# A change to a kernel

A Trainium2 kernel in raw Bass. Each change is traced through the code before it is run; then its result is given, and at the end why.

## The inputs

The reference program's inputs, by name, type and shape:

~~~text
x: float32 [128, 32, 512]
itok_B_0_15: int32 [128]
itok_B_3_7: int32 [128]
itok_B_2_6: int32 [128]
itok_B_0_7: int32 [128]
itok_B_2182_4065: int32 [128]
_lenS: int32 [128]
L0_cond_weights: float32 [16, 32, 32]
L1_cond_A: float32 [8, 512, 16]
L1_cond_B: float32 [8, 16, 512]
L2_cond_W_gate: float32 [1376, 512]
L2_cond_W_up: float32 [1376, 512]
L2_cond_W_down: float32 [512, 1376]
L2_cond_A_gate: float32 [1, 16, 16, 512]
L2_cond_B_gate: float32 [1, 16, 1376, 16]
L2_cond_A_up: float32 [1, 16, 16, 512]
L2_cond_B_up: float32 [1, 16, 1376, 16]
L2_cond_A_down: float32 [1, 16, 16, 1376]
L2_cond_B_down: float32 [1, 16, 512, 16]
L3_cond_W_sess: float32 [8, 32, 64]
L3_cond_b_sess: float32 [8, 64]
L3_cond_W2: float32 [64, 32]
L3_cond_b2: float32 [32]
~~~

## The kernel

This version passes the check below. Parts that the changes do not touch are left out, as marked.

~~~python
BATCH, CH, T = 128, 32, 512
P = 128
NBG = P // CH
G = BATCH // NBG
KH = T // P
F = 1376
FC = -(-F // P)
FLAST = F - (FC - 1) * P
RK = 16
NA1, NA2, NS = 8, 16, 8
HID = 64
BLOCKS = [(0, 512), (512, 512), (1024, F - 1024)]
BROW = 2 * F + T
AGU, AGD = 2 * KH * RK, FC * RK
FQ = 16
FP = F // FQ
def build(nc, bass, mybir, x, c0, c1, c2, c3, seqlen, chans, W0, A1, B1, Wg, Wu, Wd, Ag, Bg, Au, Bu,
          Ad, Bd, W3, b3, W2, b2, out):
    from contextlib import ExitStack
    F32, R32, I32, I16 = mybir.dt.float32, mybir.dt.float32r, mybir.dt.int32, mybir.dt.int16
    ALU, ACT = mybir.AluOpType, mybir.ActivationFunctionType
    ctx = ExitStack()
    with ctx:
        ctx.enter_context(nc.allow_non_contiguous_dma(reason="small tables, once"))
        def sb(name, shape, dt):
            return ctx.enter_context(nc.sbuf_tensor(name, shape, dt))
        def sem(name):
            return ctx.enter_context(nc.semaphore(name))
# ... lines 29 to 42 stand in the diff
        w0i = sb("w0i", [P, P], F32)
# ... lines 44 to 54 stand in the diff
        x2h, x2l = sb("x2h", [P, T], R32), sb("x2l", [P, T], R32)
# ... lines 56 to 76 stand in the diff
                n = 4
                for s in shape[1:]:
                    n *= s
# ... lines 80 to 83 left out
        st = at(at_w)
# ... lines 85 to 92 left out
        tab2 = st("tab2", [P, NA2, AGU + AGD], F32)
        tab1 = st("tab1", [P, NA1, KH * RK], F32)
        pbg = st("pbg", [FP, FQ, NA2, RK], F32)
# ... lines 96 to 101 stand in the diff
        pbd = st("pbd", [P, KH, NA2, RK], F32)
        pb1 = st("pb1", [P, KH, NA1, RK], F32)
        nwd = at(at_work)("nwd", [P, KH, F], F32)
# ... lines 105 to 107 left out
        scr_b2 = nc.dram_tensor("scr_b2", [NA2, 2, RK, BROW], F32, kind="Internal").ap()
        bank = [ctx.enter_context(nc.psum_tensor(f"bank{i}", [P, 512], F32)) for i in range(8)]
        GATE = [bank[0], bank[2], bank[0]]
# ... lines 111 to 130 stand in the diff
        s_dn = [sem(f"s_dn{j}") for j in range(3)]
# ... lines 132 to 138 stand in the diff
        s_atl = [sem(f"s_atl{j}") for j in range(3)]
        s_x3r, s_x3h, s_x3l = sem("s_x3r"), sem("s_x3h"), sem("s_x3l")
        s_gelu = [sem(f"s_gelu{j}") for j in range(2)]
        s_gh = [sem(f"s_gh{j}") for j in range(2)]
        s_gl = [sem(f"s_gl{j}") for j in range(2)]
        s_f1, s_f2, s_f3 = sem("s_f1"), sem("s_f2"), sem("s_f3")
        def seen(eng, s, count):
            if not (isinstance(count, int) and count == 0):
                eng.wait_ge(s, count)
        ring_src = {"bg1": (bg1, 0, 512), "bgd": (bgd, 0, 512)}
        for j, (f0, n) in enumerate(BLOCKS):
            ring_src[f"gate{j}"] = (bgu, f0, n)
# ... lines 151 to 166 stand in the diff
            return src[:, o:o + n], ringh[:, i, 0:n], ringl[:, i, 0:n]
        def ring_loaded(eng, u, g):
            if u == "bg1":
                eng.wait_ge(d_bg1, 64 * (g + 2))
            elif u == "bgd":
                eng.wait_ge(d_bgd, 64 * (g + 1))
            else:
                eng.wait_ge(d_bgu, 64 * (g + 1))
# ... lines 175 to 181 left out
        def weight_out(w, low):
            src = bank[w % 8]
            if w < 24:
                t, k, j = w // 12, (w % 12) // 3, w % 3
                f0, n = BLOCKS[j]
# ... lines 187 to 206 stand in the diff
        @block.sync
        def _(sp):
            for i, c in enumerate((c0, c1, c2, c3)):
                sp.dma_start(idx[i:i + 1, :], c.rearrange("(o b) -> o b", o=1)).then_inc(d_small, 16)
# ... lines 211 to 214 left out
            sp.dma_start(nbd[:], Bd[0].rearrange("a (p q) r -> p a (q r)", q=KH)).then_inc(d_bn, 16)
            sp.dma_start(nb1[:], A1.rearrange("a (p q) r -> p a (q r)", q=KH)).then_inc(d_bn, 16)
# ... lines 217 to 307 left out
            sp.wait_ge(d_out, 16 * G)
        @block.gpsimd
        def _(pool):
            nc.gpsimd.memset(w0raw[:], 0.0).then_inc(s_zero, 1)
            nc.gpsimd.memset(w3raw[:], 0.0).then_inc(s_zero, 1)
            nc.gpsimd.memset(w2raw[:], 0.0).then_inc(s_zero, 1)
            nc.gpsimd.iota(pidx[:, 0:1], pattern=[[0, 1]], base=0, channel_multiplier=1).then_inc(s_iota, 1)
            nc.gpsimd.iota(iota_t[:], pattern=[[1, T]], base=0, channel_multiplier=0).then_inc(s_iota, 1)
            nc.gpsimd.memset(ident[:], 0.0).then_inc(s_ident, 1)
# ... lines 317 to 327 stand in the diff
            pool.wait_ge(s_zero, 3)
            pool.wait_ge(s_ident, 2)
            def low(dst, src, high, s):
                nc.gpsimd.tensor_tensor(dst, src, f(high), ALU.subtract).then_inc(s, 1)
            def ring_low(u, g):
                ring_loaded(pool, u, g)
                pool.wait_ge(s_rh[u], ring_count(u, g))
                src, h, l = ring_views(u)
                low(l, src, h, s_rl[u])
# ... lines 337 to 339 left out
            def w0_low(n):
                pool.wait_ge(d_w0, 64 * (n + 1))
                seen(pool, s_w0l, n)
                nc.gpsimd.tensor_tensor(w0i[:], w0raw[:], ident[:], ALU.add).then_inc(s_w0i, 1)
                pool.wait_ge(s_w0i, n + 1)
                pool.wait_ge(s_w0h, n + 1)
                low(w0l[:], w0i[:], w0h[:], s_w0l)
            def gathered_low(dst, raw, s_high, s_low, n):
                pool.wait_ge(s_high, n + 1)
# ... lines 349 to 354 stand in the diff
            ring_low("bg1", -1)
            gathered_low(agu, agur, s_aguh, s_agul, 0)
            def step(g, prev, nxt):
# ... lines 358 to 365 stand in the diff
                    gathered_low(ag1, ag1r, s_ag1h, s_ag1l, g + 1)
                ring_low("gate2", g)
                ring_low("up2", g)
# ... lines 369 to 374 stand in the diff
        def _(act):
            act.wait_ge(s_zero, 3)
            for half in range(2):
                q = slice(HID * half, HID * half + HID)
                act.dma_start(w2raw[q, HID + CH * half:HID + CH * half + CH], W2).then_inc(d_small, 16)
                act.dma_start(b3t[q, :], b3.rearrange("a h -> h a")).then_inc(d_small, 16)
            for b in range(NBG):
                act.dma_start(b2col[CH * b:CH * b + CH, :], b2.rearrange("(s o) -> s o", o=1)).then_inc(d_small, 16)
# ... lines 383 to 386 left out
            for u in range(11):
# ... lines 388 to 392 left out
                elif u < 5:
                    which, s = (u - 1) // 2, (u - 1) % 2
                    dst = tab2[:, 8 * s:8 * s + 8, which * KH * RK:(which + 1) * KH * RK]
                    last = nc.scalar.copy(dst.rearrange("p a (k r) -> p k a r", r=RK),
                                          src[:].rearrange("p (k a r) -> p k a r", k=KH, r=RK))
                else:
# ... lines 399 to 402 left out
                    last = nc.scalar.copy(dst.rearrange("p a (k r) -> p k a r", r=RK),
                                          src[:, 0:full * P].rearrange("p (k a r) -> p k a r", k=full, r=RK))
                    if j == 2:
                        c = FC - 1
# ... lines 407 to 412 stand in the diff
                if w == 0:
# ... lines 414 to 421 stand in the diff
                ring_loaded(act, u, g)
                ring_free(act, u, g)
                src, h, _ = ring_views(u)
                copy(h, src, s_rh[u])
# ... lines 426 to 435 left out
                copy(w0h[:], w0i[:], s_w0h)
            def gathered_high(dst, raw, d, used, s, n):
                act.wait_ge(d, 64 * (n + 1))
# ... lines 439 to 470 stand in the diff
                act.wait_ge(s_tr[j], g + 1)
                if j == 2:
                    act.wait_ge(s_dn[0], g + 1)
# ... lines 474 to 495 left out
            def last_layer_b(g):
                act.wait_ge(s_o, g + 1)
                act.wait_ge(s_gl[0], g + 1)
                nc.scalar.activation(graw[:, 0, :], M[:], ACT.Identity, bias=b2col[:, 0:1]).then_inc(s_f1, 1)
            def w3_high(g):
                act.wait_ge(d_w3, 64 * (g + 1))
# ... lines 502 to 547 stand in the diff
        def _(dve):
            chain = [0]
            def link(ins):
                chain[0] += 1
                ins.then_inc(s_chain, 1)
                dve.wait_ge(s_chain, chain[0])
            link(nc.vector.memset(tab2[FLAST:P, :, AGU + AGD - RK:AGU + AGD], 0.0))
            link(nc.vector.memset(mask[:], 0.0))
            for b in range(NBG):
                q = slice(CH * b, CH * b + CH)
# ... lines 558 to 570 stand in the diff
                dve.wait_ge(s_tb, u + 1)
                src = bank[u % 4]
                if u < 16:
                    t, s, q = u // 8, (u // 4) % 2, u % 4
                    dst = rows2[:, s, t * F:(t + 1) * F].rearrange("p (m q i) -> p q i m", q=4, i=4)[:, q]
                    last = nc.vector.tensor_copy(dst, src[:, 0:4 * FP].rearrange("p (i m) -> p i m", i=4))
                elif u < 18:
                    dst = rows2[:, u - 16, 2 * F:BROW].rearrange("p (m i) -> p i m", i=KH)
                    last = nc.vector.tensor_copy(dst, src[:].rearrange("p (i m) -> p i m", i=KH))
                else:
                    last = nc.vector.tensor_copy(rows1[:].rearrange("p (m i) -> p i m", i=KH),
# ... lines 582 to 589 left out
            for half in range(2):
                q = slice(HID * half, HID * half + HID)
                which = bci[q, :].rearrange("p (g s b) -> p b g s", s=2, b=2)[:, half]
                for a in range(NS):
                    dst = btmp[q] if a else meta[q, :, 2:4]
                    link(nc.vector.tensor_scalar(dst, which, float(a), b3t[q, a:a + 1], ALU.is_equal, ALU.mult))
# ... lines 596 to 667 stand in the diff
                    nc.vector.tensor_tensor(atl[:, 0, 0:2 * P], TP[:, 0:2 * P], f(ath[:, 0, 0:2 * P]), ALU.subtract)
                    low(atl[0:FLAST, 0, 2 * P:3 * P], TP[0:FLAST, 2 * P:3 * P], ath[0:FLAST, 0, 2 * P:3 * P], s_atl[j])
                else:
                    low(atl[:, j, :], TP[:], ath[:, j, :], s_atl[j])
# ... lines 672 to 675 left out
            def finish(g):
                dve.wait_ge(s_f1, g + 1)
                nc.vector.scalar_tensor_tensor(out=graw[:, 1, :], in0=iota_t[:], scalar=cols[:, 1:2], in1=graw[:, 0, :],
                                               op0=ALU.is_lt, op1=ALU.mult).then_inc(s_f2, 1)
                dve.wait_ge(s_f2, g + 1)
                nc.vector.tensor_tensor(x3raw[:], x3raw[:], graw[:, 1, :], ALU.add).then_inc(s_f3, 1)
            def next_cols(g):
# ... lines 683 to 689 stand in the diff
                mul(1, g)
                act_low(0, g)
# ... lines 692 to 722 stand in the diff
        def _(pe):
            pe.wait_ge(s_ident, 2)
            def tr(dst, src, n):
                return nc.tensor.transpose(dst, src, ident[0:n, 0:n])
            def b_unit(u):
                if u == 0:
                    pe.wait_ge(s_perm, 4)
# ... lines 730 to 732 left out
                for i in range(4):
                    if u < 16:
                        t, s, q = u // 8, (u // 4) % 2, u % 4
                        src = (pbg, pbu)[t][:, 4 * q + i, 8 * s:8 * s + 8, :].rearrange("p a r -> p (a r)")
                        last = tr(dst[:, i * FP:(i + 1) * FP], src, FP)
# ... lines 738 to 765 left out
            for w in range(35):
# ... lines 767 to 771 left out
                if w < 24:
                    t, k, j = w // 12, (w % 12) // 3, w % 3
                    for c in range(4 * j, min(FC, 4 * j + 4)):
                        m = min(P, F - c * P)
                        o = (c - 4 * j) * P
                        last = tr(dst[:, o:o + m], (nwg, nwu)[t][0:m, c, k * P:(k + 1) * P], m)
                else:
                    c = w - 24
                    m = min(P, F - c * P)
                    for k in range(KH):
                        last = tr(dst[0:m, k * P:(k + 1) * P], nwd[:, k, c * P:c * P + m], P)
                last.then_inc(s_tw, 1)
            def passes(dst, sh, sl, mh, ml, first, last_):
# ... lines 785 to 850 stand in the diff
                    pe.wait_ge(s_atl[j - 1], g + 1)
                else:
# ... lines 853 to 887 stand in the diff
                for half in range(2):
                    passes(HB[half][:], chunk(w3h, half), chunk(w3l, half), xsh[:], xsl[:], True, True) \
                        .then_inc(s_h[half], 1)
            def layer3_b(g):
                for half in range(2):
                    pe.wait_ge(s_gl[half], g + 1)
                    o = HID * (1 - half)
                    last = passes(M[:], w2h[:, o:o + P], w2l[:, o:o + P], gh[:, half, :], gl[:, half, :], half == 0, half == 1)
# ... lines 896 to 938 stand in the diff
        "L0_cond_weights", "L1_cond_A", "L1_cond_B", "L2_cond_W_gate", "L2_cond_W_up", "L2_cond_W_down",
        "L2_cond_A_gate", "L2_cond_B_gate", "L2_cond_A_up", "L2_cond_B_up", "L2_cond_A_down",
        "L2_cond_B_down", "L3_cond_W_sess", "L3_cond_b_sess", "L3_cond_W2", "L3_cond_b2"]
def kernel(**inputs):
# ... lines 943 to 949 left out
    for name in _INS:
        a = _np.ascontiguousarray(inputs[name])
        arrays[f"in_{name}_dram"] = a
        args.append(nc.dram_tensor(f"in_{name}_dram", a.shape, _mybir.dt.from_np(a.dtype), kind="ExternalInput").ap())
# ... lines 954 to 957 left out
~~~

## The check

Each version is built for the chip and then run in the instruction-level simulator with its race detector on. The run must end, and the outputs must be finite and agree with the reference within bounds. A version can fail by a data race, a semaphore race, a deadlock, NaN or inf, wrong values, a read of memory that it has not written, or a refusal by the build. The simulator fills memory that was never written with NaN and refuses most reads of bytes that still belong to an earlier tile. The race detector takes semaphore waits and drains, with what follows from them, as order. Queue order serves between TensorE's matmuls and transposes, except in the row-tile case below; on another engine it does not order a compute instruction's write after an earlier compute instruction's read, whatever the distance. It also counts as data races, when nothing orders them, two engines on one PSUM bank and 32-partition quadrant, reads included; two matmuls from different row tiles of one tiling mode into one bank and quadrant; and two Pool instructions in which different Q7 cores both read or both write the same 16 partitions, the cores being counted from each operand's start partition. A wait on an engine's compute instruction covers its earlier compute instructions. Most reads of SBUF or PSUM bytes last written under another tensor's name are refused, padding included.

## Change 1, to the kernel above

~~~diff
--- before.py
+++ after.py
@@ -29,14 +29,13 @@
         def f(ap):
             return ap.bitcast(F32)
         ident = sb("ident", [P, P], F32)
-        ident_r = sb("ident_r", [P, P], R32)
         mask = sb("mask", [P, P], F32)
-        both = sb("both", [P, P], F32)
         pidx = sb("pidx", [P, 4], I32)
         colf = sb("colf", [P, 4], F32)
         iota_t = sb("iota_t", [P, T], I16)
         meta = sb("meta", [P, G, 4], F32)
         cols = sb("cols", [P, 4], F32)
+        scrap = sb("scrap", [P, 1], F32)
         b2col = sb("b2col", [P, 1], F32)
         idx = sb("idx", [4, BATCH], I32)
         w0raw = sb("w0raw", [P, P], F32)
@@ -44,11 +43,10 @@
         w0h, w0l = sb("w0h", [P, P], R32), sb("w0l", [P, P], R32)
         w3raw = sb("w3raw", [P, NBG * HID], F32)
         w3h, w3l = sb("w3h", [P, NBG * HID], R32), sb("w3l", [P, NBG * HID], R32)
-        w2raw = sb("w2raw", [P, 192], F32)
         w2h, w2l = sb("w2h", [P, 192], R32), sb("w2l", [P, 192], R32)
         at_w = nc.sbuf_base
         wguh, wgul = (sb(n, [P, KH, 2 * F], R32) for n in ("wguh", "wgul"))
-        wdh, wdl = (sb(n, [P, FC, T], R32) for n in ("wdh", "wdl"))
+        wdh, wdl = sb("wdh", [P, FC, T + P], R32), sb("wdl", [P, FC, T], R32)
         at_work = nc.sbuf_base
         xraw = sb("xraw", [P, T], F32)
         xsh, xsl = sb("xsh", [P, T], R32), sb("xsl", [P, T], R32)
@@ -56,21 +54,24 @@
         x3raw = sb("x3raw", [P, T], F32)
         ag1r, ag1 = sb("ag1r", [P, NBG, KH * RK], F32), sb("ag1", [P, KH, P], R32)
         agur, agu = sb("agur", [P, NBG, AGU], F32), sb("agu", [P, 2 * KH, P], R32)
-        agdr, agd = sb("agdr", [P, NBG, AGD], F32), sb("agd", [P, FC, P], R32)
+        agdr, agd = sb("agdr", [P, NBG, AGD], F32), wdh[:, :, T:T + P]
         bg1 = sb("bg1", [P, T], F32)
         bgu = sb("bgu", [P, 2 * F], F32)
         bgd = sb("bgd", [P, T], F32)
         ringh, ringl = (sb(n, [P, 2, 512], R32) for n in ("ringh", "ringl"))
-        tma, tmb = sb("tma", [P, P], F32), sb("tmb", [P, P], F32)
-        tm = {"t1": tma, "td": tmb, "tg": tma, "tu": tmb}
-        tms = sb("tms", [P, P], F32)
-        hh = sb("hh", [P, P], R32)
-        ts = {c: sb(f"ts_{c}", [P, P], R32) for c in ("t1", "tg", "tu", "td")}
-        sil, act_ = sb("sil", [P, 512], F32), sb("act_", [P, 512], F32)
+        tm = sb("tm", [P, 2 * P], F32)
+        tsum_x, tsum_gu = sb("tsum_x", [P, P], F32), sb("tsum_gu", [P, 2 * P], F32)
+        tsum = {"t1": tsum_x, "td": tsum_x, "gu": tsum_gu}
+        hh, tms = sb("hh", [P, 2 * P], R32), sb("tms", [P, 2 * P], F32)
+        ts_x, ts_gu = sb("ts_x", [P, P], R32), sb("ts_gu", [P, 2 * P], R32)
+        ts = {"t1": ts_x, "td": ts_x, "gu": ts_gu}
+        sil = sb("sil", [P, 512], F32)
         ath, atl = (sb(n, [P, 2, 512], R32) for n in ("ath", "atl"))
+        x2row = sb("x2row", [P, T], F32)
         graw = sb("graw", [P, 2, T], F32)
         gh, gl = (sb(n, [P, 2, T], R32) for n in ("gh", "gl"))
         x1h, x1l = gh[:, 1, :], gl[:, 1, :]
+        x1row = graw[:, 1, :]
         def at(place):
             here = [place]
             def alloc(name, shape, dt):
@@ -96,6 +97,7 @@
         bci, bcc, bcs = (st(n, [P, BATCH], I32) for n in ("bci", "bcc", "bcs"))
         b3t = st("b3t", [P, NS], F32)
         btmp = st("btmp", [P, G, 2], F32)
+        w2raw = st("w2raw", [P, 192], F32)
         st = at(at_work)
         nwg, nwu = (st(n, [P, FC, T], F32) for n in ("nwg", "nwu"))
         pbu = st("pbu", [FP, FQ, NA2, RK], F32)
@@ -111,20 +113,25 @@
         UP = [bank[1], bank[3], bank[1]]
         X, TP, D, M = bank[4], bank[5], bank[6], bank[7]
         HB = [D, TP]
+        R, C = bank[2], bank[3]
+        HALF = T // 2
+        COEF = {"t1": C[:, 0:P], "td": M[:, HALF:HALF + P], "gu": C[:, 0:2 * P]}
+        TURNED = {"t1": C[:, P:2 * P], "td": TP[:, 0:P], "gu": C[:, 2 * P:4 * P]}
         d_small, d_bn, d_an, d_wn = sem("d_small"), sem("d_bn"), sem("d_an"), sem("d_wn")
         d_scr = sem("d_scr")
         d_x, d_w0, d_ag1, d_bg1, d_agu = (sem(f"d_{n}") for n in ("x", "w0", "ag1", "bg1", "agu"))
         d_bgu, d_agd, d_bgd, d_w3, d_out = (sem(f"d_{n}") for n in ("bgu", "agd", "bgd", "w3", "out"))
         s_zero, s_iota, s_ident, s_chain, s_const = (sem(f"s_{n}") for n in ("zero", "iota", "ident", "chain", "const"))
         s_tb, s_eb, s_ta, s_ea, s_tw, s_wh, s_wl = (sem(f"s_{n}") for n in ("tb", "eb", "ta", "ea", "tw", "wh", "wl"))
-        s_w2h, s_perm, s_two = sem("s_w2h"), sem("s_perm"), sem("s_two")
+        s_w2h, s_perm = sem("s_w2h"), sem("s_perm")
         s_xh, s_xl, s_w0i, s_w0h, s_w0l = (sem(f"s_{n}") for n in ("xh", "xl", "w0i", "w0h", "w0l"))
         s_ag1h, s_ag1l, s_aguh, s_agul, s_agdh, s_agdl = (sem(f"s_{n}") for n in ("ag1h", "ag1l", "aguh", "agul", "agdh", "agdl"))
         s_w3h, s_w3l, s_meta = sem("s_w3h"), sem("s_w3l"), sem("s_meta")
-        RING = ["gate0", "up0", "gate1", "up1", "gate2", "up2", "bg1", "bgd"]
+        RING = ["bgd", "gate0", "up0", "gate1", "up1", "gate2", "up2", "bg1"]
         s_rh = {u: sem(f"s_rh_{u}") for u in RING}
         s_rl = {u: sem(f"s_rl_{u}") for u in RING}
-        s_l0, s_l1a, s_l1b, s_ag, s_au = (sem(f"s_{n}") for n in ("l0", "l1a", "l1b", "ag", "au"))
+        s_l0, s_l1a, s_l1b, s_ga = (sem(f"s_{n}") for n in ("l0", "l1a", "l1b", "ga"))
+        s_x1r, s_tx1, s_x2r, s_tx2, s_pre = (sem(f"s_{n}") for n in ("x1r", "tx1", "x2r", "tx2", "pre"))
         s_gate = [sem(f"s_gate{j}") for j in range(3)]
         s_up = [sem(f"s_up{j}") for j in range(3)]
         s_tr = [sem(f"s_tr{j}") for j in range(3)]
@@ -132,7 +139,8 @@
         s_ad, s_x3, s_o = sem("s_ad"), sem("s_x3"), sem("s_o")
         s_h = [sem(f"s_h{j}") for j in range(2)]
         s_x1h, s_x1l, s_x2h, s_x2l = (sem(f"s_{n}") for n in ("x1h", "x1l", "x2h", "x2l"))
-        s_tm, s_sum, s_hh, s_tms, s_ts = ({c: sem(f"s_{n}_{c}") for c in ts} for n in ("tm", "sum", "hh", "tms", "ts"))
+        s_tm, s_sum, s_tt, s_hh, s_tms, s_ts = ({c: sem(f"s_{n}_{c}") for c in ts}
+                                                for n in ("tm", "sum", "tt", "hh", "tms", "ts"))
         s_sil = [sem(f"s_sil{j}") for j in range(3)]
         s_mul = [sem(f"s_mul{j}") for j in range(3)]
         s_ath = [sem(f"s_ath{j}") for j in range(3)]
@@ -151,16 +159,17 @@
             ring_src[f"up{j}"] = (bgu, F + f0, n)
         def ring_free(eng, u, g):
             i = RING.index(u)
-            if u == "gate0":
+            if u == "bgd":
+                eng.wait_ge(s_up[2], g + 1)
+            elif u == "gate0":
                 eng.wait_ge(s_l1b, g + 1)
             elif u == "up0":
                 seen(eng, s_x3, g)
             elif u == "bg1":
                 seen(eng, s_gate[2], g + 1)
-            elif u == "bgd":
-                eng.wait_ge(s_up[2], g + 1)
             else:
-                eng.wait_ge((s_gate, s_up)[i % 2][i // 2 - 1], g + 1)
+                j = int(u[-1])
+                eng.wait_ge((s_gate if u.startswith("gate") else s_up)[j - 1], g + 1)
         def ring_views(u):
             src, o, n = ring_src[u]
             i = RING.index(u) % 2
@@ -187,20 +196,17 @@
                 return (wguh, wgul)[low][:, k, t * F + f0:t * F + f0 + n], src[:, 0:n]
             c = w - 24
             n = P if c < FC - 1 else FLAST
-            return (wdh, wdl)[low][0:n, c, :], src[0:n, :]
+            return (wdh, wdl)[low][0:n, c, 0:T], src[0:n, :]
         def parts(split):
             v = split[:].rearrange("p k (b c r) -> p c k b r", b=NBG, c=2)
             return v[:, 0], v[:, 1]
-        SUM = {"t1": GATE[1], "td": M, "tg": GATE[1], "tu": UP[1]}
         def stack_before(eng, c, n, alone=False):
             if c == "t1":
-                seen(eng, s_ts["tu"], n)
+                seen(eng, s_ts["gu"], n)
             elif c == "td":
-                eng.wait_ge(s_ts["tu"], n + 1) if alone else eng.wait_ge(s_ts["t1"], n + 2)
-            elif c == "tg":
+                eng.wait_ge(s_ts["gu"], n + 1) if alone else eng.wait_ge(s_ts["t1"], n + 2)
+            else:
                 eng.wait_ge(s_ts["t1"], 1) if alone else eng.wait_ge(s_ts["td"], n)
-            else:
-                eng.wait_ge(s_ts["tg"], n + 1)
         x_rows = x.rearrange("b c t -> (b c) t")
         out_rows = out.rearrange("b c t -> (b c) t")
         block = ctx.enter_context(nc.Block())
@@ -317,11 +323,6 @@
             pool.wait_ge(s_ident, 1)
             nc.gpsimd.affine_select(out=ident[:], in_=ident[:], compare_op=ALU.not_equal, fill=1.0, base=0,
                                     pattern=[[-1, P]], channel_multiplier=1).then_inc(s_ident, 1)
-            nc.gpsimd.memset(both[:], 0.0).then_inc(s_two, 1)
-            for i, shift in enumerate((0, RK, -RK)):
-                pool.wait_ge(s_two, i + 1)
-                nc.gpsimd.affine_select(out=both[:], in_=both[:], compare_op=ALU.not_equal, fill=1.0, base=shift,
-                                        pattern=[[-1, P]], channel_multiplier=1).then_inc(s_two, 1)
             pool.wait_ge(d_bn, 96)
             nc.gpsimd.tensor_copy(pbd[:].rearrange("p q a r -> p a q r"), nbd[:].rearrange("p a (q r) -> p a q r", r=RK)).then_inc(s_perm, 1)
             nc.gpsimd.tensor_copy(pb1[:].rearrange("p q a r -> p a q r"), nb1[:].rearrange("p a (q r) -> p a q r", r=RK)).then_inc(s_perm, 1)
@@ -349,6 +350,10 @@
                 high, lo = parts(dst)
                 nc.gpsimd.tensor_tensor(lo, raw[:].rearrange("p b (k r) -> p k b r", r=RK), f(high),
                                         ALU.subtract).then_inc(s_low, 1)
+            def keep_x2(g):
+                seen(pool, d_out, 16 * g if isinstance(g, int) else g * 16)
+                pool.wait_ge(s_x2r, g + 1)
+                nc.gpsimd.tensor_copy(x3raw[:], x2row[:]).then_inc(s_pre, 1)
             x_low(0)
             w0_low(0)
             gathered_low(ag1, ag1r, s_ag1h, s_ag1l, 0)
@@ -358,8 +363,8 @@
                 ring_low("gate0", g)
                 ring_low("up0", g)
                 ring_low("gate1", g)
+                ring_low("up1", g)
                 gathered_low(agd, agdr, s_agdh, s_agdl, g)
-                ring_low("up1", g)
                 if nxt:
                     x_low(g + 1)
                     w0_low(g + 1)
@@ -369,6 +374,7 @@
                 if nxt:
                     ring_low("bg1", g)
                     gathered_low(agu, agur, s_aguh, s_agul, g + 1)
+                keep_x2(g)
                 ring_low("bgd", g)
             loop(pool, step)
         @block.scalar
@@ -407,6 +413,8 @@
                         last = nc.scalar.copy(tab2[0:FLAST, 8 * s:8 * s + 8, AGU + c * RK:AGU + (c + 1) * RK],
                                               src[0:FLAST, 2 * P:3 * P].rearrange("p (a r) -> p a r", r=RK))
                 last.then_inc(s_ea, 1)
+            act.wait_ge(d_small, 16 * 15)
+            nc.scalar.copy(w2h[:], w2raw[:]).then_inc(s_w2h, 1)
             act.wait_ge(d_scr, 128)
             for w in range(35):
                 act.wait_ge(s_tw, w + 1)
@@ -414,8 +422,6 @@
                     act.wait_ge(s_const, 1)
                 dst, src = weight_out(w, 0)
                 nc.scalar.copy(dst, src).then_inc(s_wh, 1)
-            act.wait_ge(d_small, 16 * 15)
-            nc.scalar.copy(w2h[:], w2raw[:]).then_inc(s_w2h, 1)
             def copy(dst, src, s):
                 nc.scalar.activation(dst, src, ACT.Copy).then_inc(s, 1)
             def ring_high(u, g):
@@ -439,32 +445,32 @@
                 seen(act, used, n)
                 copy(parts(dst)[0], raw[:].rearrange("p b (k r) -> p k b r", r=RK), s)
             def stack_high(c, k, alone=False):
-                act.wait_ge(s_sum[c], k + 1)
+                act.wait_ge(s_tt[c], k + 1)
                 stack_before(act, c, k, alone)
-                copy(hh[:], SUM[c][:, P:2 * P], s_hh[c])
-            def prepare_high(n):
-                act.wait_ge(s_l0, n + 1)
-                seen(act, s_l1a, n)
+                n = ts[c].shape[1]
+                copy(hh[:, 0:n], TURNED[c], s_hh[c])
+            def x1_high(n):
+                act.wait_ge(s_tx1, n + 1)
                 copy(x1h, X[:], s_x1h)
+            def x2_high(n):
+                act.wait_ge(s_tx2, n + 1)
+                copy(x2h[:], X[:], s_x2h)
             x_high(0)
             w0_high(0)
             gathered_high(ag1, ag1r, d_ag1, s_l1a, s_ag1h, 0)
             ring_loaded(act, "bg1", -1)
             _src, _h, _ = ring_views("bg1")
             copy(_h, _src, s_rh["bg1"])
-            gathered_high(agu, agur, d_agu, s_au, s_aguh, 0)
-            prepare_high(0)
+            gathered_high(agu, agur, d_agu, s_ga, s_aguh, 0)
+            x1_high(0)
             stack_high("t1", 0)
-            act.wait_ge(s_l1b, 1)
-            copy(x2h[:], X[:], s_x2h)
-            stack_high("tg", 0, True)
-            stack_high("tu", 0)
+            x2_high(0)
             def silu(j, g):
                 act.wait_ge(s_gate[j], g + 1)
                 if j:
-                    act.wait_ge(s_mul[j - 1], g + 1)
-                else:
-                    seen(act, s_mul[2], g)
+                    act.wait_ge(s_tr[j - 1], g + 1)
+                else:
+                    seen(act, s_tr[2], g)
                 n = BLOCKS[j][1]
                 nc.scalar.activation(sil[:, 0:n], GATE[j][:, 0:n], ACT.Silu).then_inc(s_sil[j], 1)
             def act_high(j, g):
@@ -502,46 +508,50 @@
                 act.wait_ge(s_meta, g + 1)
                 seen(act, s_h[1], g)
                 nc.scalar.activation(w3h[:], w3raw[:], ACT.Copy, scale=cols[:, 0:1]).then_inc(s_w3h, 1)
+            def x3_high(g, last):
+                act.wait_ge(s_x3r, g + 1)
+                act.wait_ge(s_l0, g + 1 if last else g + 2)
+                copy(xsh[:], x3raw[:], s_x3h)
             def step(g, prev, nxt):
                 ring_high("gate0", g)
+                stack_high("gu", g, not prev)
                 ring_high("up0", g)
+                if prev:
+                    x3_high(g - 1, False)
                 silu(0, g)
                 ring_high("gate1", g)
-                gathered_high(agd, agdr, d_agd, s_ad, s_agdh, g)
+                ring_high("up1", g)
                 if prev:
                     last_layer_a(g - 1)
-                ring_high("up1", g)
+                    nc.scalar.activation(scrap[:], colf[:, 0:1], ACT.Silu)
+                gathered_high(agd, agdr, d_agd, s_ad, s_agdh, g)
                 if nxt:
                     x_high(g + 1)
                     w0_high(g + 1)
                     gathered_high(ag1, ag1r, d_ag1, s_l1a, s_ag1h, g + 1)
-                silu(1, g)
                 ring_high("gate2", g)
                 ring_high("up2", g)
+                silu(1, g)
                 act_high(0, g)
                 if prev:
                     last_layer_b(g - 1)
                 silu(2, g)
                 if nxt:
                     ring_high("bg1", g)
-                    gathered_high(agu, agur, d_agu, s_au, s_aguh, g + 1)
-                    prepare_high(g + 1)
+                    gathered_high(agu, agur, d_agu, s_ga, s_aguh, g + 1)
                 act_high(1, g)
+                if nxt:
+                    x1_high(g + 1)
+                w3_high(g)
                 ring_high("bgd", g)
-                w3_high(g)
                 if nxt:
                     stack_high("t1", g + 1)
                 act_high(2, g)
                 if nxt:
-                    act.wait_ge(s_l1b, g + 2)
-                    copy(x2h[:], X[:], s_x2h)
+                    x2_high(g + 1)
                 stack_high("td", g, not nxt)
-                if nxt:
-                    stack_high("tg", g + 1)
-                    stack_high("tu", g + 1)
-                act.wait_ge(s_x3r, g + 1)
-                copy(xsh[:], x3raw[:], s_x3h)
             loop(act, step)
+            x3_high(G - 1, True)
             last_layer_a(G - 1)
             last_layer_b(G - 1)
         @block.vector
@@ -558,13 +568,10 @@
                 link(nc.vector.memset(mask[q, q], 1.0))
             dve.wait_ge(s_iota, 2)
             dve.wait_ge(s_ident, 2)
-            link(nc.vector.tensor_copy(ident_r[:], ident[:]))
             link(nc.vector.tensor_scalar(pidx[:, 1:2], pidx[:, 0:1], CH - 1, None, ALU.bitwise_and))
             link(nc.vector.tensor_scalar(pidx[:, 2:3], pidx[:, 0:1], 4, 1, ALU.logical_shift_right, ALU.bitwise_and))
             link(nc.vector.tensor_copy(colf[:, 0:2], pidx[:, 1:3]))
             link(nc.vector.tensor_scalar(colf[:, 2:3], colf[:, 1:2], -2.0, 1.0, ALU.mult, ALU.add))
-            dve.wait_ge(s_two, 4)
-            link(nc.vector.tensor_tensor(both[:], both[:], mask[:], ALU.mult))
             dve.wait_ge(d_bn, 96)
             nc.vector.tensor_copy(pbg[:].rearrange("p q a r -> p a q r"), nbg[:].rearrange("p a (q r) -> p a q r", r=RK)).then_inc(s_perm, 1)
             for u in range(19):
@@ -596,72 +603,84 @@
                     if a:
                         link(nc.vector.tensor_tensor(meta[q, :, 2:4], meta[q, :, 2:4], btmp[q], ALU.add))
             nc.vector.tensor_copy(cols[:], meta[:, 0, :]).then_inc(s_const, 1)
+            dve.wait_ge(s_w2h, 1)
+            link(nc.vector.tensor_tensor(w2l[:], w2raw[:], f(w2h[:]), ALU.subtract))
             for w in range(35):
                 dve.wait_ge(s_wh, w + 1)
                 dst, src = weight_out(w, 1)
                 high, _ = weight_out(w, 0)
                 nc.vector.tensor_tensor(dst, src, f(high), ALU.subtract).then_inc(s_wl, 1)
-            dve.wait_ge(s_w2h, 1)
-            link(nc.vector.tensor_tensor(w2l[:], w2raw[:], f(w2h[:]), ALU.subtract))
             def low(dst, src, high, s):
                 nc.vector.tensor_tensor(dst, src, f(high), ALU.subtract).then_inc(s, 1)
-            def masked(c, psum, scale, k):
-                nc.vector.scalar_tensor_tensor(out=tm[c][:], in0=psum, scalar=scale, in1=mask[:],
-                                               op0=ALU.mult, op1=ALU.mult).then_inc(s_tm[c], 1)
+            def add_parts(c, scale, k, product, before, count, free, times):
+                dve.wait_ge(product, k + 1)
+                seen(dve, s_sum[before], count)
+                n = ts[c].shape[1]
+                w = n // P
+                nc.vector.scalar_tensor_tensor(
+                    out=tm[:, 0:n].rearrange("p (w n) -> p w n", w=w), in0=COEF[c].rearrange("p (w n) -> p w n", w=w),
+                    scalar=scale, in1=mask[:].unsqueeze(1).broadcast_to([P, w, P]),
+                    op0=ALU.mult, op1=ALU.mult).then_inc(s_tm[c], 1)
+                dve.wait_ge(s_tm[c], k + 1)
+                seen(dve, s_tt[free], times)
+                v = tm[:, 0:n].rearrange("p (b c r) -> p b c r", c=2, r=RK)
+                q = [v[:, :, i:i + 1, :].broadcast_to([P, w * NBG, 2, RK]) for i in range(2)]
+                nc.vector.tensor_tensor(tsum[c][:].rearrange("p (b c r) -> p b c r", c=2, r=RK), q[0], q[1],
+                                        ALU.add).then_inc(s_sum[c], 1)
             def stack(c, k, alone=False):
                 dve.wait_ge(s_hh[c], k + 1)
                 stack_before(dve, c, k, alone)
-                nc.vector.tensor_scalar(tms[:], SUM[c][:, P:2 * P], colf[:, 1:2], None, ALU.mult).then_inc(s_tms[c], 1)
+                n = ts[c].shape[1]
+                nc.vector.tensor_scalar(tms[:, 0:n], TURNED[c], colf[:, 1:2], None, ALU.mult).then_inc(s_tms[c], 1)
                 dve.wait_ge(s_tms[c], k + 1)
-                nc.vector.scalar_tensor_tensor(out=ts[c][:], in0=f(hh[:]), scalar=colf[:, 2:3], in1=tms[:],
+                nc.vector.scalar_tensor_tensor(out=ts[c][:], in0=f(hh[:, 0:n]), scalar=colf[:, 2:3], in1=tms[:, 0:n],
                                                op0=ALU.mult, op1=ALU.add).then_inc(s_ts[c], 1)
-            def masked_t1(n):
-                dve.wait_ge(s_l1a, n + 1)
-                seen(dve, s_sum["tg"], n)
-                masked("t1", GATE[1][:, 0:P], 1.0, n)
+            def add_t1(n):
+                add_parts("t1", 1.0, n, s_l1a, "gu", n, "td", n)
             def stack_t1(n):
-                seen(dve, s_l1b, n)
+                if not (isinstance(n, int) and n < 2):
+                    dve.wait_ge(s_x3, n - 1)
                 stack("t1", n)
-            def masked_td(g):
-                dve.wait_ge(s_ad, g + 1)
-                dve.wait_ge(s_sum["tu"], g + 1)
-                masked("td", M[:, 0:P], 0.5, g)
-            def stack_td(g, alone):
-                seen(dve, s_x3, g)
-                stack("td", g, alone)
-            def masked_gu(n):
-                dve.wait_ge(s_ag, n + 1)
-                dve.wait_ge(s_sum["t1"], n + 1)
-                masked("tg", GATE[1][:, 0:P], 0.5, n)
-                dve.wait_ge(s_au, n + 1)
-                seen(dve, s_sum["td"], n)
-                masked("tu", UP[1][:, 0:P], 0.5, n)
-            def stack_gu(n, alone=False):
-                seen(dve, s_gate[2], n)
-                stack("tg", n, alone)
+            def add_td(g, last):
+                if last:
+                    add_parts("td", 0.5, g, s_ad, "gu", g + 1, "td", g)
+                else:
+                    add_parts("td", 0.5, g, s_ad, "t1", g + 2, "t1", g + 2)
+            def stack_td(g, last):
+                dve.wait_ge(s_l1b, g + 1 if last else g + 2)
+                stack("td", g, last)
+            def add_gu(n, first):
+                add_parts("gu", 0.5, n, s_ga, "t1" if first else "td", 1 if first else n, "gu", n)
+            def stack_gu(n, first):
                 seen(dve, s_up[2], n)
-                stack("tu", n)
+                stack("gu", n, first)
+            def x1_row(n):
+                dve.wait_ge(s_l0, n + 1)
+                if not (isinstance(n, int) and n < 2):
+                    dve.wait_ge(s_f3, n - 1)
+                nc.vector.tensor_copy(x1row, R[:]).then_inc(s_x1r, 1)
             def x1_low(n):
                 dve.wait_ge(s_x1h, n + 1)
                 low(x1l, X[:], x1h, s_x1l)
+            def x2_row(n):
+                dve.wait_ge(s_l1b, n + 1)
+                seen(dve, s_pre, n)
+                nc.vector.tensor_copy(x2row[:], R[:]).then_inc(s_x2r, 1)
             def x2_low(n):
                 dve.wait_ge(s_x2h, n + 1)
                 low(x2l[:], X[:], x2h[:], s_x2l)
+            x1_row(0)
             x1_low(0)
-            masked_t1(0)
+            add_t1(0)
             stack_t1(0)
+            x2_row(0)
             x2_low(0)
-            masked_gu(0)
-            stack_gu(0, True)
+            add_gu(0, True)
             def mul(j, g):
                 dve.wait_ge(s_sil[j], g + 1)
                 dve.wait_ge(s_up[j], g + 1)
-                if j:
-                    dve.wait_ge(s_tr[j - 1], g + 1)
-                else:
-                    seen(dve, s_tr[2], g)
                 n = BLOCKS[j][1]
-                nc.vector.tensor_tensor(act_[:, 0:n], UP[j][:, 0:n], sil[:, 0:n], ALU.mult).then_inc(s_mul[j], 1)
+                nc.vector.tensor_tensor(sil[:, 0:n], UP[j][:, 0:n], sil[:, 0:n], ALU.mult).then_inc(s_mul[j], 1)
             def act_low(j, g):
                 dve.wait_ge(s_ath[j], g + 1)
                 if j == 2:
@@ -683,7 +702,17 @@
                 if isinstance(g, int) and g == 0:
                     dve.wait_ge(s_const, 1)
                 nc.vector.tensor_copy(cols[:], meta[:, bass.ds(g, 1), :].rearrange("p g c -> p (g c)")).then_inc(s_meta, 1)
+            def x3_row(g):
+                dve.wait_ge(s_x3, g + 1)
+                dve.wait_ge(s_pre, g + 1)
+                nc.vector.tensor_tensor(x3raw[:, 0:HALF], D[:, 0:HALF], x3raw[:, 0:HALF], ALU.add)
+                nc.vector.tensor_tensor(x3raw[:, HALF:T], M[:, 0:HALF], x3raw[:, HALF:T], ALU.add).then_inc(s_x3r, 1)
+                dve.wait_ge(s_x3h, g + 1)
+                low(xsl[:], x3raw[:], xsh[:], s_x3l)
             def step(g, prev, nxt):
+                stack_gu(g, not prev)
+                if prev:
+                    x3_row(g - 1)
                 mul(0, g)
                 if prev:
                     gelu_low(g - 1)
@@ -692,31 +721,28 @@
                 if prev:
                     finish(g - 1)
                 next_cols(g)
+                if nxt:
+                    x1_row(g + 1)
                 mul(2, g)
+                act_low(1, g)
                 if nxt:
                     x1_low(g + 1)
-                act_low(1, g)
-                if nxt:
-                    masked_t1(g + 1)
-                    stack_t1(g + 1)
                 dve.wait_ge(s_w3h, g + 1)
                 nc.vector.scalar_tensor_tensor(out=w3l[:], in0=w3raw[:], scalar=cols[:, 0:1], in1=f(w3h[:]),
                                                op0=ALU.mult, op1=ALU.subtract).then_inc(s_w3l, 1)
+                if nxt:
+                    add_t1(g + 1)
+                    stack_t1(g + 1)
                 act_low(2, g)
                 if nxt:
+                    x2_row(g + 1)
                     x2_low(g + 1)
-                masked_td(g)
-                if nxt:
-                    masked_gu(g + 1)
+                add_td(g, not nxt)
+                if nxt:
+                    add_gu(g + 1, False)
                 stack_td(g, not nxt)
-                if nxt:
-                    stack_gu(g + 1)
-                dve.wait_ge(s_x3, g + 1)
-                seen(dve, d_out, 16 * g if isinstance(g, int) else g * 16)
-                nc.vector.tensor_copy(x3raw[:], D[:]).then_inc(s_x3r, 1)
-                dve.wait_ge(s_x3h, g + 1)
-                low(xsl[:], x3raw[:], xsh[:], s_x3l)
             loop(dve, step)
+            x3_row(G - 1)
             gelu_low(G - 1)
             finish(G - 1)
         @block.tensor
@@ -785,66 +811,64 @@
                 nc.tensor.matmul(dst, sh, mh, start=first, stop=False)
                 nc.tensor.matmul(dst, sl, mh, start=False, stop=False)
                 return nc.tensor.matmul(dst, sh, ml, start=False, stop=last_)
-            def rank_a(dst, split, k, h, l, first, last_):
-                n = h.shape[0]
-                nc.tensor.matmul(dst, split[0:n, k, :], h, start=first, stop=False)
-                return nc.tensor.matmul(dst, split[0:n, k, :], l, start=False, stop=last_)
-            def add_parts(c, k):
-                pe.wait_ge(s_tm[c], k + 1)
-                nc.tensor.matmul(SUM[c][:, P:2 * P], both[:], tm[c][:], start=True, stop=True).then_inc(s_sum[c], 1)
+            def turn(c, k):
+                pe.wait_ge(s_sum[c], k + 1)
+                for i in range(ts[c].shape[1] // P):
+                    last = tr(TURNED[c][:, i * P:(i + 1) * P], tsum[c][:, i * P:(i + 1) * P], P)
+                last.then_inc(s_tt[c], 1)
             def chunk(ap, k):
                 return ap[:, k * P:(k + 1) * P]
             def layer0(n):
                 pe.wait_ge(s_xl, n + 1)
                 pe.wait_ge(s_w0l, n + 1)
+                seen(pe, s_mul[1], n)
+                passes(R[:], w0h[:], w0l[:], xsh[:], xsl[:], True, True).then_inc(s_l0, 1)
+            def turn_x(src, ready, done, n):
+                pe.wait_ge(ready, n + 1)
+                for k in range(KH):
+                    last = tr(chunk(X, k), chunk(src, k), P)
+                last.then_inc(done, 1)
+            def turn_x1(n):
                 seen(pe, s_x2l, n)
-                for k in range(KH):
-                    last = passes(chunk(X, k), chunk(xsh, k), chunk(xsl, k), w0h[:], w0l[:], k == 0, k == KH - 1)
-                last.then_inc(s_l0, 1)
+                turn_x(x1row, s_x1r, s_tx1, n)
+            def turn_x2(n):
+                turn_x(x2row, s_x2r, s_tx2, n)
             def layer1_a(n):
                 pe.wait_ge(s_x1l, n + 1)
                 pe.wait_ge(s_ag1l, n + 1)
-                seen(pe, s_mul[1], n)
                 for k in range(KH):
-                    last = rank_a(GATE[1][:, 0:P], ag1, k, chunk(x1h, k), chunk(x1l, k), k == 0, k == KH - 1)
+                    nc.tensor.matmul(COEF["t1"], chunk(x1h, k), ag1[:, k, :], start=(k == 0), stop=False)
+                    last = nc.tensor.matmul(COEF["t1"], chunk(x1l, k), ag1[:, k, :], start=False, stop=(k == KH - 1))
                 last.then_inc(s_l1a, 1)
-            def rank_b(dst, stat, u, n, first, last_):
+            def rank_b(dst, stat, u, n, o=0, check=True):
                 i = RING.index(u) % 2
-                nc.tensor.matmul(dst, stat, ringh[:, i, 0:n], start=first, stop=False)
-                return nc.tensor.matmul(dst, stat, ringl[:, i, 0:n], start=False, stop=last_)
-            def layer1_b(n, g):
+                nc.tensor.matmul(dst, stat, ringh[:, i, o:o + n], start=False, stop=False, skip_group_check=not check)
+                return nc.tensor.matmul(dst, stat, ringl[:, i, o:o + n], start=False, stop=True, skip_group_check=not check)
+            def layer1_b(n):
                 pe.wait_ge(s_ts["t1"], n + 1)
                 pe.wait_ge(s_rl["bg1"], n + 1)
-                i = RING.index("bg1") % 2
-                for k in range(KH):
-                    for part in (ringh, ringl):
-                        last = nc.tensor.matmul(chunk(X, k), part[:, i, k * P:(k + 1) * P], ts["t1"][:],
-                                                start=False, stop=True, skip_group_check=True)
-                last.then_inc(s_l1b, 1)
+                rank_b(R[:], ts_x[:], "bg1", T, check=False).then_inc(s_l1b, 1)
             def rank_gu_a(n):
                 pe.wait_ge(s_x2l, n + 1)
                 pe.wait_ge(s_agul, n + 1)
-                for which, dst, s in ((0, GATE[1], s_ag), (1, UP[1], s_au)):
-                    for k in range(KH):
-                        last = rank_a(dst[:, 0:P], agu, which * KH + k, chunk(x2h, k), chunk(x2l, k), k == 0, k == KH - 1)
-                    last.then_inc(s, 1)
-            def gate_up(j, g):
+                for k in range(KH):
+                    both = agu[:].rearrange("p (w k) n -> p k w n", w=2)[:, k]
+                    nc.tensor.matmul(COEF["gu"], chunk(x2h, k), both, start=(k == 0), stop=False)
+                    last = nc.tensor.matmul(COEF["gu"], chunk(x2l, k), both, start=False, stop=(k == KH - 1))
+                last.then_inc(s_ga, 1)
+            def dense(which, j):
                 f0, n = BLOCKS[j]
-                if j == 0:
-                    seen(pe, s_mul[2], g)
-                elif j == 2:
-                    pe.wait_ge(s_mul[0], g + 1)
-                else:
-                    pe.wait_ge(s_ts["tu"], g + 1)
-                for which, dst, c, s in ((0, GATE[j], "tg", s_gate), (1, UP[j], "tu", s_up)):
-                    o = which * F + f0
-                    for k in range(KH):
-                        passes(dst[:, 0:n], chunk(x2h, k), chunk(x2l, k), wguh[:, k, o:o + n], wgul[:, k, o:o + n],
-                               k == 0, False)
-                    pe.wait_ge(s_ts[c], g + 1)
-                    u = ("gate", "up")[which] + str(j)
-                    pe.wait_ge(s_rl[u], g + 1)
-                    rank_b(dst[:, 0:n], ts[c][:], u, n, False, True).then_inc(s[j], 1)
+                dst, o = (GATE, UP)[which][j], which * F + f0
+                for k in range(KH):
+                    passes(dst[:, 0:n], chunk(x2h, k), chunk(x2l, k), wguh[:, k, o:o + n], wgul[:, k, o:o + n],
+                           k == 0, False)
+            def rank_gu_b(which, j, g):
+                n = BLOCKS[j][1]
+                pe.wait_ge(s_ts["gu"], g + 1)
+                u = ("gate", "up")[which] + str(j)
+                pe.wait_ge(s_rl[u], g + 1)
+                rank_b((GATE, UP)[which][j][:, 0:n], ts_gu[:, which * P:(which + 1) * P], u, n) \
+                    .then_inc((s_gate, s_up)[which][j], 1)
             def transpose_act(j, g):
                 pe.wait_ge(s_mul[j], g + 1)
                 if j:
@@ -853,35 +877,34 @@
                     seen(pe, s_gelu[1], g)
                 for i in range(-(-BLOCKS[j][1] // P)):
                     m = min(P, BLOCKS[j][1] - i * P)
-                    last = tr(TP[0:m, i * P:(i + 1) * P], act_[:, i * P:i * P + m], P)
+                    last = tr(TP[0:m, i * P:(i + 1) * P], sil[:, i * P:i * P + m], P)
                 last.then_inc(s_tr[j], 1)
-            def residual(g):
-                seen(pe, s_gelu[0], g)
-                for k in range(KH):
-                    nc.tensor.matmul(chunk(D, k), chunk(x2h, k), ident_r[:], start=(k == 0), stop=False)
-                    nc.tensor.matmul(chunk(D, k), chunk(x2l, k), ident_r[:], start=False, stop=False)
-            def down(j, g):
-                pe.wait_ge(s_atl[j], g + 1)
-                if j == 0:
+            def down(c, g):
+                j, i = c // 4, c % 4
+                if c == 0:
                     pe.wait_ge(s_agdl, g + 1)
+                    seen(pe, s_gelu[0], g)
                     seen(pe, s_f1, g)
-                slot = j % 2
-                pieces = []
-                for i in range(-(-BLOCKS[j][1] // P)):
-                    c = 4 * j + i
-                    m = min(P, F - c * P)
-                    pieces.append((c, m) + tuple(a[0:m, slot, i * P:(i + 1) * P] for a in (ath, atl)))
-                for c, m, h, l in pieces:
-                    last = rank_a(M[:, 0:P], agd, c, h, l, c == 0, c == FC - 1)
-                if j == 2:
+                if i == 0:
+                    pe.wait_ge(s_atl[j], g + 1)
+                m = min(P, F - c * P)
+                h, l = (a[0:m, j % 2, i * P:(i + 1) * P] for a in (ath, atl))
+                end = c == FC - 1
+                for stat in (h, l):
+                    nc.tensor.matmul(D[:, 0:HALF], stat, wdh[0:m, c, 0:HALF], start=(c == 0 and stat is h), stop=False)
+                    last = nc.tensor.matmul(M[:, 0:HALF + P], stat, wdh[0:m, c, HALF:T + P],
+                                            start=(c == 0 and stat is h), stop=(end and stat is l))
+                if end:
                     last.then_inc(s_ad, 1)
-                for c, m, h, l in pieces:
-                    last = passes(D[:], h, l, wdh[0:m, c, :], wdl[0:m, c, :], False, False)
-                last.then_inc(s_dn[j], 1)
+                nc.tensor.matmul(D[:, 0:HALF], h, wdl[0:m, c, 0:HALF], start=False, stop=end)
+                last = nc.tensor.matmul(M[:, 0:HALF], h, wdl[0:m, c, HALF:T], start=False, stop=end, skip_group_check=end)
+                if i == 3 or end:
+                    last.then_inc(s_dn[j], 1)
             def rank_down_b(g):
                 pe.wait_ge(s_ts["td"], g + 1)
                 pe.wait_ge(s_rl["bgd"], g + 1)
-                rank_b(D[:], ts["td"][:], "bgd", 512, False, True).then_inc(s_x3, 1)
+                rank_b(D[:, 0:HALF], ts_x[:], "bgd", HALF, 0, check=False)
+                rank_b(M[:, 0:HALF], ts_x[:], "bgd", HALF, HALF, check=False).then_inc(s_x3, 1)
             def layer3_a(g):
                 pe.wait_ge(s_x3l, g + 1)
                 pe.wait_ge(s_w3l, g + 1)
@@ -896,43 +919,57 @@
                 last.then_inc(s_o, 1)
             pe.wait_ge(s_wl, 35)
             layer0(0)
+            turn_x1(0)
             layer1_a(0)
-            add_parts("t1", 0)
-            layer1_b(0, -1)
+            turn("t1", 0)
+            layer1_b(0)
+            turn_x2(0)
             rank_gu_a(0)
-            add_parts("tg", 0)
-            add_parts("tu", 0)
             def step(g, prev, nxt):
-                gate_up(0, g)
+                seen(pe, s_mul[2], g)
+                dense(0, 0)
+                turn("gu", g)
+                if prev:
+                    rank_down_b(g - 1)
+                dense(1, 0)
+                rank_gu_b(0, 0, g)
+                rank_gu_b(1, 0, g)
                 if prev:
                     layer3_a(g - 1)
-                gate_up(1, g)
+                dense(0, 1)
+                rank_gu_b(0, 1, g)
+                dense(1, 1)
+                rank_gu_b(1, 1, g)
                 transpose_act(0, g)
                 if prev:
                     layer3_b(g - 1)
-                gate_up(2, g)
+                pe.wait_ge(s_mul[0], g + 1)
+                dense(0, 2)
+                rank_gu_b(0, 2, g)
                 if nxt:
                     layer0(g + 1)
                 transpose_act(1, g)
-                residual(g)
-                down(0, g)
-                if nxt:
-                    layer1_a(g + 1)
-                transpose_act(2, g)
-                if nxt:
-                    add_parts("t1", g + 1)
-                down(1, g)
-                if nxt:
-                    layer1_b(g + 1, g)
-                down(2, g)
+                dense(1, 2)
+                rank_gu_b(1, 2, g)
+                if nxt:
+                    turn_x1(g + 1)
+                for c in range(FC):
+                    down(c, g)
+                    if c == 1 and nxt:
+                        layer1_a(g + 1)
+                    if c == 3 and nxt:
+                        turn("t1", g + 1)
+                    if c == 3:
+                        transpose_act(2, g)
+                    if c == 5 and nxt:
+                        layer1_b(g + 1)
+                    if c == 7 and nxt:
+                        turn_x2(g + 1)
                 if nxt:
                     rank_gu_a(g + 1)
-                add_parts("td", g)
-                if nxt:
-                    add_parts("tg", g + 1)
-                    add_parts("tu", g + 1)
-                rank_down_b(g)
+                turn("td", g)
             loop(pe, step)
+            rank_down_b(G - 1)
             layer3_a(G - 1)
             layer3_b(G - 1)
 _INS = ["x", "itok_B_0_15", "itok_B_3_7", "itok_B_2_6", "itok_B_0_7", "itok_B_2182_4065", "_lenS",
~~~

### Trace

1. The diff in order.
- Tensors: `ident_r`, `both`, `act_` go; `scrap`, `x2row`, wide `tm`/`tsum`/`hh`/`tms`/`ts_gu` come. `wdh` becomes `[P, FC, T + P]` and `agd` is its last P columns. `x1row` is `graw[:, 1, :]`. `w2raw` moves to the `at_w` overlay.
- PSUM names: `R` is bank 2, `C` bank 3. `COEF["td"]` is `M[:, 256:384]`, bank 7. `TURNED["td"]` is `TP[:, 0:P]`, bank 5.
- Ring: `bgd` moves to the front of `RING`; `ring_free` follows.
- Semaphores: `s_ag`/`s_au` become `s_ga`; `s_tt`, `s_x1r`, `s_tx1`, `s_x2r`, `s_tx2`, `s_pre` come; `s_two` goes.
- Pool: `keep_x2` copies `x2row` to `x3raw`; `up1` moves before `agd`.
- ACT: `w2h` is cast earlier; `x3_high` moves into the next step.
- DVE: `add_parts` moves here; `x3_row` adds D and M; `mul` writes `sil` in place.
- PE: layer 0 gives rows, then `turn_x`; `down(c, g)` splits its output over D and M.

2. Overlay: can ACT overwrite `w2raw` before DVE reads it for `w2l`? `s_const` rises before that read, so ACT may begin writing `wguh` at w = 0. `w2raw` follows at least `tab2` (19456 B), `tab1` (2048) and `pbg` (16384) in the overlay, so it starts past byte 37888. Writes w = 0..7 go to k = 0, 1, 2 of t = 0, ending at 2·11008 + 4096 = 26112. Later w reuse banks, `bank[w % 8]`; the PE wait for that reuse is in omitted lines. The low parts, which DVE writes, follow `link(...)` on `w2l`. No printed line shows an overlap.

3. Ring slots: slot 0 holds `bgd`, `up0`, `up1`, `up2`; slot 1 holds `gate0`, `gate1`, `gate2`, `bg1`. In step g, `up0` waits `seen(eng, s_x3, g)`, which is `rank_down_b(g-1)`, the reader of `bgd`. `bgd` waits `s_up[2]` at g+1; `gate0` waits `s_l1b` at g+1. Each waits for the last reader of its own slot, so the indices agree.

4. Does PE stop at step 1 in `rank_down_b(0)`? It needs `s_ts["td"]` = 1. DVE's `stack_td(0)` needs `s_l1b` ≥ 2 (`layer1_b(1)` at c = 5 of step 0) and `s_hh`. ACT's copy needs `s_tt["td"]`, from `turn("td", 0)` at the end of PE's step 0. `s_rl["bgd"]` comes from Pool's end of step 0. Before that Pool does `keep_x2(0)`, which needs only `s_x2r` ≥ 1. `x2_row(1)` waits `s_pre` ≥ 1, met by that copy. No cycle shows here. At the last step, `rank_down_b(G - 1)` after the loop has the same producers.

5. `x3raw`: `keep_x2(g)` waits `d_out` 16·g, the previous store. `x3_row` waits `s_pre` and `s_x3`. Its first half carries no increment, but the second's `s_x3r` covers an earlier instruction of the same engine. `x3_high(g-1, False)` waits `s_l0` ≥ g+1, so `xsh` has been read by `layer0(g)`. Ordered.

6. Banks 2 and 3: `layer0(g+1)` starts R after `s_mul[1]` ≥ g+1, and `mul(1, g)` follows `silu(1, g)`, so both readers are done. `layer1_b` adds with `start=False`; no other start touches bank 2 in between, so the bits stay set, which is the accumulation rule of the Trainium skill's PSUM page. It also follows `x1_row` through `turn_x1`. In C, `turn` waits `s_sum`, after DVE's read of `COEF`. `dense(1, 1)` follows `rank_gu_b`'s wait on `s_ts["gu"]`, after both readers of `TURNED["gu"]`. Clean.

7. `sil` in place: `silu(1, g)` waits `s_tr[0]` ≥ g+1, and `silu(0, g)` waits `s_tr[2]` ≥ g, so the transposes have read the product before it is replaced. `mul` reads one PSUM operand and one SBUF operand, which is legal for VectorE.

8. Bank 7 in `down`. At c = 0, the M matmul with `stat` = h starts 384 columns; D starts likewise. Before that, `seen(pe, s_f1, g)` covers ACT's read of M, and `seen(pe, s_gelu[0], g)` its read of D. For c = 10, `end` is true and m = 1376 − 1280 = 96, a contraction size, so the output still covers 128 partitions. The order on PE is:
- D with h, M with h, D with l, M with l;
- `if end: last.then_inc(s_ad, 1)`, on that last M matmul;
- `nc.tensor.matmul(D[:, 0:HALF], h, wdl[...])`;
- `last = nc.tensor.matmul(M[:, 0:HALF], h, wdl[...], ...)`, with `s_dn[2]`.

So one more write to bank 7 comes after `s_ad`. In the version before, the matmuls after `s_ad` wrote only D.

9. Does the reader of M wait for that write? `add_td(g, last)` calls `add_parts("td", 0.5, g, s_ad, ...)`, which waits `dve.wait_ge(product, k + 1)`, that is `s_ad` ≥ g+1, then reads `COEF["td"]` = `M[:, 256:384]` on all partitions. At g = 0 the other waits are `s_sum["t1"]` ≥ 2 and `s_tm["td"]` ≥ 1, DVE's own, and `s_tt["t1"]` ≥ 2, from `turn("t1", 1)` at c = 3; the last two stand after the read in any case.

10. Could an earlier DVE wait cover it? Before `add_td(0)` DVE runs `act_low(2)` (transposes at c = 3), `x2_row(1)` (`s_l1b` at c = 5) and `x2_low(1)` (`s_x2h`, from `turn_x2(1)` at c = 7). All these PE points precede c = 10. `s_dn[2]` is not among the printed waits on this path. In the last step, `s_sum["gu"]` and an old `s_tt["td"]` give no more.

11. The columns differ, 0..255 against 256..383, but both accesses are in bank 7 and in all four quadrants. The Trainium skill's PSUM page says that a TensorE write and a VectorE read of one bank and quadrant collide even at disjoint columns. The check counts that as a data race. The read follows the fourth matmul of c = 10 while the sixth is still free to run, and this occurs in every step.

12. Remaining places: `agd` lies in bytes of `wdh` that the weight writes, now `0:T`, avoid, and both halves are written by ACT and Pool before `s_agdl`. `turn("td", g)` writes TP after `s_sum["td"]`, behind `act_low(2)`. `x3_row` reads D and M after `s_x3`, and the next PE writes there wait `s_x3l`. No further fault appears.

13. Forecast: the arithmetic and the ring hold, and no deadlock shows. The first fault expected is the unordered pair on bank 7 in step 0, between the `wdl` matmul into `M[:, 0:HALF]` and DVE's read of `COEF["td"]`, because `s_ad` is raised two matmuls too early for a bank-level guard. The race detector should report it.

Verdict before the run: it fails with a data race (chance of passing: 6 in 100).

### Result

The version deadlocked.

~~~text
DeadlockException: Deadlock detected!
simulate(): machine quiescent with 9 timeline(s) still parked — deadlock:
  Core 0: PE waits for DVE, DVE waits for PE.
  The program has branches, so an instruction said to be still to come may never run.
  Core 0: PE is stuck at I-2989 (Matmult, kernel.py:752): s_sum_t1 (Sem192) is 1 and must be >= 2. DVE I-2286 (TensorTensor, kernel.py:628) would add 1, but DVE is stuck at it; 1 more instruction would add to it.
  Core 0: DVE is stuck at I-2286 (TensorTensor, kernel.py:628): s_tt_td (Sem196) is 0 and must be >= 1. PE I-3059 (Matmult, kernel.py:752) would add 1, but comes 63 instructions after I-2989, where PE is stuck; 2 more instructions would add to it.
  Core 0: ACT is stuck at I-1805 (EventSemaphore, just before kernel.py:426): s_tt_t1 (Sem195) is 1 and must be >= 2. PE I-2989 (Matmult, kernel.py:752) would add 1, but PE is stuck at it; 1 more instruction would add to it.
  Core 0: SP is stuck at I-3741 (FusedRegOps, just before kernel.py:294): s_f3 (Sem230) is 0 and must be >= 1. DVE I-2352 (TensorTensor, kernel.py:700) would add 1, but comes 39 instructions after I-2286, where DVE is stuck; 2 more instructions would add to it.
  Core 0: PL is stuck at I-1544 (TensorTensor, kernel.py:332): s_rh_gate0 (Sem144) is 1 and must be >= 2. ACT I-1827 (Activation, kernel.p
~~~

## Trying a fix

In step 0 PE's `turn("t1", 1)`, at c = 3, needs `s_sum_t1` 2. DVE I-2286 would raise it but needs `s_tt_td` 1, which `turn("td", 0)` gives only after that turn. ACT needs `s_tt_t1` 2; the PL line is cut. The new `add_t1` passes "td", n. Yet sums into `tsum_x` run t1(0), t1(1), td(0), t1(2), td(1): before t1(n) only td(n-2) must be turned, so the count is n - 1, and none for n below 2, t1(0) being covered through `s_hh`. The other free counts agree. Deferring the sum would leave td(0) to overwrite the order, so the count is mended. Step 9's early `s_ad` on bank 7 is also real; `s_dn[2]` marks the last write to M, so `add_td` should wait for it.

~~~diff
--- before.py
+++ after.py
@@ -637,5 +637,5 @@
                                                op0=ALU.mult, op1=ALU.add).then_inc(s_ts[c], 1)
             def add_t1(n):
-                add_parts("t1", 1.0, n, s_l1a, "gu", n, "td", n)
+                add_parts("t1", 1.0, n, s_l1a, "gu", n, "td", max(n - 1, 0) if isinstance(n, int) else n - 1)
             def stack_t1(n):
                 if not (isinstance(n, int) and n < 2):
@@ -644,7 +644,7 @@
             def add_td(g, last):
                 if last:
-                    add_parts("td", 0.5, g, s_ad, "gu", g + 1, "td", g)
-                else:
-                    add_parts("td", 0.5, g, s_ad, "t1", g + 2, "t1", g + 2)
+                    add_parts("td", 0.5, g, s_dn[2], "gu", g + 1, "td", g)
+                else:
+                    add_parts("td", 0.5, g, s_dn[2], "t1", g + 2, "t1", g + 2)
             def stack_td(g, last):
                 dve.wait_ge(s_l1b, g + 1 if last else g + 2)
~~~

At n = 1 the wait vanishes; at n = 2 it asks for `s_tt_td` 1, raised at the end of PE's step 0, so the cycle opens while `tsum_x` stays guarded. `s_dn[2]` rises once a step, at c = 10, on the last matmul into M, and nothing before it in PE's queue needs `add_td`, so no new cycle arises. The left-out waits, and races that the deadlock hid in later steps, remain the risk; the printed orders show none. Chance of passing: 77 in 100.

The patched version passed the check.

The pass confirms that the deadlock is gone in the simulator (the patched version was not run on a chip). It does not prove the `s_dn[2]` hunk, which no run tested alone. By the code both hunks cure: `tsum_x` keeps its guard, and the read of bank 7 gives up only its overlap with the last two matmuls of `down`. The try's reason against deferring the sum does not hold: `add_td(0, ...)` waits for `s_tt["t1"]` 2, so td(0) overwrites nothing still needed. Deferring fails because PE's `turn("t1", 1)`, which needs the sum, stands before `turn("td", 0)`. Also, the try's "nothing before it in PE's queue needs `add_td`" is true only of the same step's `add_td`: `rank_down_b(g - 1)` needs that of the step before, which makes no cycle.

## Why change 1 failed

The rule is in the code: an increment must not stand behind the wait that needs it, and a guard on a shared buffer has to count the last reader before this write, not one still to come. Before the change `t1` and `td` had `tma` and `tmb`, PE formed the sums in PSUM, and `masked_t1` waited for nothing from `td`. A chip would hang too: the Trainium skill's page on debugging hangs names an unsatisfiable set of semaphore waits as a cause.

The second fault falls under the bank rule of step 11: where only a TensorE semaphore orders VectorE's read of a bank and quadrant, that semaphore has to rise on TensorE's last write there before the read, on a later TensorE compute instruction, or on or behind a later TensorE drain or a TensorE wait that covers that write. Before the change the matmuls of `down` after `s_ad` wrote only D.

The trace in hindsight. Step 4 asked about a cycle but tested only the waits behind `rank_down_b`; its "No cycle shows here" was false for PE's step 0, which stops before its end. No step evaluated the arguments of `add_t1`. Step 6 took `turn` waiting on `s_sum` as order without asking what raises `s_sum["t1"]`, and step 13's "no deadlock shows" rested on that. Step 12's "No further fault appears" was false for the same reason, and so was the forecast of a data race as the first fault.

The bank 7 fault of steps 8 to 11 follows from the code, but no run showed it: DVE stops in `add_t1(1)` before `add_td(0)`, so it could not come first. The patched version does not have it, since `add_td` waits for `s_dn[2]`, raised on the last matmul of `down` into M.

To carry over. When a change makes two chains share a buffer and guards it with a semaphore count, put the first real index into each wait and find its increment in the other engine's program order. An increment that stands behind a wait for the guarded instruction is a deadlock.
